# A change to a kernel

A Trainium2 kernel in raw Bass. Each change is traced through the code before it is run; then its result is given, and at the end why.

## The inputs

From the reference program:

~~~python
kernel_name = 'mk_flamingo_gated_d2_seqx_r8_2ea24b'
~~~

The reference program's inputs, by name, type and shape:

~~~text
x: float32 [32, 56, 128]
ctx_768: float32 [32, 1500, 96]
g_xattn: float32 [2]
g_ffn: float32 [2]
L0_xattn_ln1_g: float32 [128]
L0_xattn_ln1_b: float32 [128]
L0_xattn_ln2_g: float32 [96]
L0_xattn_ln2_b: float32 [96]
L0_xattn_Wq: float32 [128, 128]
L0_xattn_bq: float32 [128]
L0_xattn_Wk: float32 [96, 128]
L0_xattn_bk: float32 [128]
L0_xattn_Wv: float32 [96, 128]
L0_xattn_bv: float32 [128]
L0_xattn_Wo: float32 [128, 128]
L0_xattn_bo: float32 [128]
L0_ffn_k0: bool [256, 512]
L0_ffn_k1: bool [512, 512]
L0_ffn_k2: bool [512, 128]
L0_ffn_s0: float32 []
L0_ffn_s1: float32 []
L0_ffn_s2: float32 []
L1_xattn_Wq: float32 [128, 1024]
L1_xattn_Wk: float32 [96, 1024]
L1_xattn_Wv: float32 [96, 1024]
L1_xattn_Wo: float32 [1024, 128]
L1_xattn_bo: float32 [128]
L1_ffn_gate_kernel: float32 [128, 16]
L1_ffn_gate_bias: float32 [16]
L1_ffn_w_gate: float32 [16, 128, 64]
L1_ffn_w_up: float32 [16, 128, 64]
L1_ffn_w_down: float32 [16, 64, 128]
L1_ffn_sw_gate: float32 [128, 128]
L1_ffn_sw_up: float32 [128, 128]
L1_ffn_sw_down: float32 [128, 128]
~~~

## The kernel

This version passes the check below. Parts that the changes do not touch are left out, as marked.

~~~python
import concourse.bass as bass
from concourse import mybir
from contextlib import ExitStack
def flamingo_two_layer_kernel(nc, a, out):
    fp32, bf16, fp16, u8 = mybir.dt.float32, mybir.dt.bfloat16, mybir.dt.float16, mybir.dt.uint8
    ALU = mybir.AluOpType
    ACT = mybir.ActivationFunctionType
    AX = mybir.AxisListType
    NB, S, D = a["x"].shape
    NK, C = a["ctx_768"].shape[1:]
    C1 = C + 1
    TOK = NB * S
    G = 4
    GT = TOK // G
    GB = NB // G
    J = 12
    DJ = 8
    KP = NK // J
    H, DH = 16, 64
    HH = H // 2
    HQ = HH * S
    E0 = a["L0_xattn_Wq"].shape[1]
    MT = 112
    NT = GT // MT
    KC = NK // 3
    FF = a["L0_ffn_k1"].shape[0]
    FT = FF // 128
    NE = a["L1_ffn_w_gate"].shape[0]
    ME = a["L1_ffn_w_gate"].shape[2]
    NP = NE // 2
    EPS = 1e-05
    NREC = 7
    NPART = 3
    NGATE = 29
    STORE_AT = 2
    NU = NE // 2 + 1
    FILL_AT = (4, 5, 11, 12)
    FILL_EVAC = (7, 8, 14, 15)
    LEAD = 3
    ROW_AT = 8
    AHEAD = 7
    REDUCE_AT = AHEAD + 1
    ORDER = [NP] + list(range(NP))
    UN = 2 * J
    NATW = C1 + 1
    ctx = ExitStack()
    with ctx:
        def sb(name, shape, dt=fp32):
            return ctx.enter_context(nc.sbuf_tensor(name, shape, dt))
        def sem(name):
            return ctx.enter_context(nc.semaphore(name))
        def wait(eng, s, value):
            if not isinstance(value, int) or value > 0:
                eng.wait_ge(s, value)
        ps = ctx.enter_context(nc.psum_tensor("ps", [128, 8, 512], fp32))
        def bank16(n, dt):
            return ps[:, n, :].bitcast(dt)
        AU = sb("AU", [128, NB, 2, HQ])
# ... lines 59 to 63 left out
        xn = sb("xn", [128, TOK])
        work = sb("work", [128, 2 * J * C + 4 * (J * NATW // 2) + 4 * (J * 128 // 2) + 4 * HQ + 4 * (HQ // 2)])
        def carver(flat, at):
            pos = [at]
            def carve(words, dt=fp32, rows=128):
                v = flat[0:rows, pos[0]:pos[0] + words]
                pos[0] += words
                return v if dt == fp32 else v.bitcast(dt)
            return carve
        carve = carver(work[:, :], 0)
        raw = [carve(J * C, rows=KP) for _ in range(2)]
        nat_hi = [carve(J * NATW // 2, bf16, KP).rearrange("p (j c) -> p j c", j=J) for _ in range(2)]
        nat_lo = [carve(J * NATW // 2, fp16, KP).rearrange("p (j c) -> p j c", j=J) for _ in range(2)]
        T_hi = [carve(J * 64, bf16).rearrange("p (j k) -> p j k", j=J) for _ in range(2)]
        T_lo = [carve(J * 64, fp16).rearrange("p (j k) -> p j k", j=J) for _ in range(2)]
        P = [carve(HQ, rows=KP) for _ in range(4)]
        P_lo = [carve(HQ // 2, fp16, KP) for _ in range(4)]
        carve = carver(work[:, :], 0)
        un = [carve(GT) for _ in range(4)]
        ydm = carve(GT)
        fo = ydm
        tnh = [carve(GT) for _ in range(2)]
        zg = tnh
        zu = [carve(GT) for _ in range(2)]
        inter = [carve(GT) for _ in range(2)]
        combT = carve(GT // 2, bf16, NPART * NE)
        pairsel = carve(NE * ME // 2, bf16, NPART * NE)
        ost = carve(NT * 128, rows=MT).rearrange("p (t d) -> p t d", t=NT)
        gw = {n: carve(k, rows=MT) for n, k in dict(
            e1=256, sc=256, sfc=256, gt=1024, eq=1024, rank=64, sel=64, top=16, grank=16, gm=16,
            msk=64, w=64, ws=4, r=4, comb=64).items()}
        comb3w = carve(((NT - 1) * NE * NPART + 128) // 2, bf16, MT)
        comb3 = comb3w[:, 0:NT * NE * NPART].rearrange("p (t e k) -> p t e k", t=NT, e=NE)
        SLOT = 2 * HQ
        carve = carver(AUflat, 0)
# ... lines 99 to 153 left out
        sd = sb("sd", [2 * ME, D])
        rows = sb("rows", [1, 7 + NE])
        sc = sb("sc", [128, 7 + NE])
        sx = sb("sx", [128, 4])
        cols = sb("cols", [128, 10])
        ln1g, ln1b, ln2g, ln2b, bq0, bk0, bo0, bo1, bv0 = (cols[:, n:n + 1] for n in range(9))
        st = sb("st", [KP, J, 6])
        recip = xn[:, TOK - NB * 2 * HQ // 128:TOK]
        mx = sb("mx", [MT, NT, 3])
        mneg = sb("mneg", [MT, NT], bf16)
        mx0 = sb("mx0", [S, 3])
        mneg0 = sb("mneg0", [128, 1], bf16)
        names = """w_in const prep_pe prep_ev prep_misc gates
            ln_mean ln_xc ln_sq ln_var ln_ve ln_rs ln_bc ln_xn
            x1 q0 qT a0 a0hi a0lo
            stA smA rsA shA x2 x2s natA_hi natA_lo fillA fevA maxA redA negA mtA rowA qkA expA ploA pvA uA
            sumB invB sumD invD recB bcB unB oB oTB yB ybB xB xh xl h1 r1 hlo1 h2 r2 hlo2 h3 xB2 aq ahi alo zrow
            natC_hi natC_lo fillC fevC maxC redC negC mtC rowC qkC expC ploC pvC uC
            sel recD bcD unD yh ydD xD score lg ge gate cT cTs gu th zg zu cw moe dn fin tr ev out_done""".split()
        s = {n: sem("s_" + n) for n in names}
        s_rawA = [sem(f"s_rawA{n}") for n in range(4)]
        s_rawC = [sem(f"s_rawC{n}") for n in range(2)]
        ctx_v = a["ctx_768"].rearrange("b (p j) c -> b p (j c)", j=J)
        cvec = lambda n: a[n].rearrange("(p a) -> p a", a=1)
        rvec = lambda n: a[n].rearrange("(a p) -> a p", a=1)
        loads = [
            (xnat, a["x"].rearrange("b s d -> (b s) d").rearrange("(t p) d -> p t d", p=128)),
            (wq0[:, :], a["L0_xattn_Wq"]), (wk0[:, :], a["L0_xattn_Wk"]), (wv0[:, :], a["L0_xattn_Wv"]),
            (wo0[:, :], a["L0_xattn_Wo"]), (bv0, cvec("L0_xattn_bv")),
            (ln1g, cvec("L0_xattn_ln1_g")), (ln1b, cvec("L0_xattn_ln1_b")),
            (cols[0:C, 2:3], cvec("L0_xattn_ln2_g")), (cols[0:C, 3:4], cvec("L0_xattn_ln2_b")),
            (bq0, cvec("L0_xattn_bq")), (bk0, cvec("L0_xattn_bk")), (bo0, cvec("L0_xattn_bo")),
            (bo1, cvec("L1_xattn_bo")),
            (rows[:, 0:2], rvec("g_xattn")), (rows[:, 2:4], rvec("g_ffn")),
            (rows[:, 4:5], rvec("L0_ffn_s0")), (rows[:, 5:6], rvec("L0_ffn_s1")), (rows[:, 6:7], rvec("L0_ffn_s2")),
            (rows[:, 7:7 + NE], rvec("L1_ffn_gate_bias")),
        ]
        loads2 = [
            (wq1, a["L1_xattn_Wq"]), (wk1, a["L1_xattn_Wk"]), (wv1, a["L1_xattn_Wv"]),
            (wo1, a["L1_xattn_Wo"].rearrange("(t p) d -> p t d", p=128)),
            (k0u, a["L0_ffn_k0"].rearrange("(i p) f -> p i f", p=128)),
            (k1u, a["L0_ffn_k1"].rearrange("(i p) f -> p i f", p=128)),
            (k2u, a["L0_ffn_k2"].rearrange("(i p) f -> p i f", p=128)),
            (gk[:, :], a["L1_ffn_gate_kernel"]),
            (wg[:, :, :], a["L1_ffn_w_gate"].rearrange("e h m -> h e m")),
            (wu[:, :, :], a["L1_ffn_w_up"].rearrange("e h m -> h e m")),
            (wd[:, :, :], a["L1_ffn_w_down"].rearrange("(t e) m h -> (e m) t h", e=2)),
            (sg[:, :], a["L1_ffn_sw_gate"]), (su[:, :], a["L1_ffn_sw_up"]), (sd[:, :], a["L1_ffn_sw_down"]),
        ]
        NL = 16 * (len(loads) + len(loads2))
        def cols_of(g):
            return slice(g * GT, g * GT + GT) if isinstance(g, int) else bass.ds(g * GT, GT)
        def later(b, n):
            return not isinstance(b, int) or b + n < NB
        def stage_a_items(eng, body):
            for b in range(4):
                body(b, b)
            with eng.Fori(1, NB // 4 - 1) as i:
                for k in range(4):
                    body(4 * i + k, k)
            for b in range(NB - 4, NB):
                body(b, b % 4)
        def parts_of(width):
            return xn[:, 0:NPART * width].rearrange("p (n k) -> p n k", n=NPART)
        def truncated(v):
            return v.bitcast(bf16)[:, 1::2]
        block = ctx.enter_context(nc.Block())
        @block.sync
        def _(eng):
            for dst, src in loads:
                eng.dma_start(dst, src).then_inc(s["w_in"], 16)
            def load_a(b, k):
                wait(eng, s["natA_lo"], b - 3)
                eng.dma_start(raw[k], ctx_v[b]).then_inc(s_rawA[k], 16)
            for b in range(4):
                load_a(b, b)
            with eng.Fori(1, NB // 4) as i:
                for k in range(4):
                    load_a(4 * i + k, k)
            def rows_of(t, n):
                return t[C + n:C + n + 1, :].rearrange("a (p k) -> a p k", p=128)
            eng.wait_ge(s["uA"], NB)
            eng.dma_start(recip[:, 0:TOK // 128], rows_of(U0, 0)).then_inc(s["sumB"], 16)
            eng.wait_ge(s["recB"], NREC)
            for n in range(NPART):
                eng.dma_start(rows_of(U0, n), parts_of(TOK // 128)[:, n, :]).then_inc(s["invB"], 16)
            def load_c(b, k):
                wait(eng, s["natC_lo"], b - 1)
                eng.dma_start(raw[k], ctx_v[b]).then_inc(s_rawC[k], 16)
            eng.wait_ge(s["natA_lo"], NB)
            load_c(0, 0)
            load_c(1, 1)
            with eng.Fori(1, NB // 2) as i:
                for k in range(2):
                    load_c(2 * i + k, k)
            eng.wait_ge(s["uC"], 2 * NB)
            eng.dma_start(recip[:, :], rows_of(AUflat, 0)).then_inc(s["sumD"], 16)
            eng.wait_ge(s["recD"], NREC)
            for n in range(NPART):
                eng.dma_start(rows_of(AUflat, n), parts_of(2 * NB * HQ // 128)[:, n, :]).then_inc(s["invD"], 16)
            out_v = out.rearrange("b s d -> (b s) d").rearrange("(g t p) d -> g p t d", t=NT, p=MT)
            with eng.Fori(0, G) as g:
                eng.wait_ge(s["ev"], g + 1)
                eng.dma_start(out_v[g], ost).then_inc(s["out_done"], 16)
            eng.wait_ge(s["out_done"], 16 * G)
        @block.gpsimd
        def _(eng):
            n = 0
            for t, v in ((ones, 1.0), (mean_w, 1.0 / D), (nhalf, -0.5)):
                eng.memset(t[:, :], v).then_inc(s["const"], 1)
                n += 1
            for t in (idf, idb, idh):
                eng.memset(t[:, :], 0.0).then_inc(s["const"], 1)
                n += 1
            eng.memset(lower[:, :, :], 1.0).then_inc(s["const"], 1)
            eng.memset(spread[:, :], 0.0).then_inc(s["const"], 1)
            for k in range(4):
                eng.memset(nat_hi[k][:, :, C:C1], 1.0).then_inc(s["const"], 1)
                eng.memset(nat_lo[k][:, :, C:C1], 0.0).then_inc(s["const"], 1)
            for k in range(2):
                eng.memset(T_hi[k], 0.0).then_inc(s["const"], 1)
                eng.memset(T_lo[k], 0.0).then_inc(s["const"], 1)
            eng.memset(mneg0[:, :], 0.0).then_inc(s["const"], 1)
            eng.memset(A0_hi[:, TOK:TOK + 128], 0.0).then_inc(s["const"], 1)
            n += 1 + 1 + 12 + 2
            eng.wait_ge(s["const"], n)
            for t in (idf, idb, idh):
                eng.affine_select(out=t[:, :], in_=t[:, :], compare_op=ALU.not_equal, fill=1.0,
                                  base=0, pattern=[[-1, 128]], channel_multiplier=1).then_inc(s["const"], 1)
            eng.affine_select(out=spread[:, :], in_=spread[:, :], compare_op=ALU.is_ge, fill=1.0,
                              base=C - 1, pattern=[[0, C]], channel_multiplier=-1).then_inc(s["const"], 1)
            eng.affine_select(out=lower[:, :, :], in_=lower[:, :, :], compare_op=ALU.is_ge, fill=0.0,
                              base=-1, pattern=[[1, NE], [-1, NE]], channel_multiplier=0)\
               .then_inc(s["const"], 1)
            def layer_norms(k):
                for g in range(G):
                    eng.wait_ge(s["ln_ve"], G * k + g + 1)
                    eng.tensor_tensor(rstd[:, g, :], rstd[:, g, :], nhalf[0:MT, :].to_broadcast([MT, NT]), ALU.pow)\
                       .then_inc(s["ln_rs"], 1)
            layer_norms(0)
            layer_norms(1)
            def rstd_a(b, k):
                eng.wait_ge(s["smA"], 7 * b + 7)
                v = sm[k % 2][:, 4, :]
                eng.tensor_tensor(v, v, nhalf[0:KP, :].to_broadcast([KP, J]), ALU.pow).then_inc(s["rsA"], 1)
            def low_part(b, k, hi, lo):
                src = raw[k].rearrange("p (j c) -> p j c", j=J)
                eng.wait_ge(hi, b + 1)
                eng.tensor_tensor(nat_lo[k][:, :, 0:C], src, nat_hi[k][:, :, 0:C], ALU.subtract)\
                   .then_inc(lo, 1)
            def low_a(b, k):
                low_part(b, k, s["natA_hi"], s["natA_lo"])
            def body_a(b, k):
                if later(b, 2):
                    low_a(b + 2, (k + 2) % 4)
                if later(b, 4):
                    rstd_a(b + 4, k)
# ... lines 311 to 329 left out
            eng.wait_ge(s["pvC"], UN * NB)
            eng.memset(pairsel, 1.0).then_inc(s["sel"], 1)
            eng.wait_ge(s["sel"], 1)
            eng.affine_select(out=pairsel, in_=pairsel, compare_op=ALU.is_ge, fill=0.0,
                              base=0, pattern=[[-NPART, NE], [0, ME]], channel_multiplier=1)\
               .then_inc(s["sel"], 1)
            eng.wait_ge(s["sel"], 2)
            eng.affine_select(out=pairsel, in_=pairsel, compare_op=ALU.is_ge, fill=0.0,
                              base=NPART - 1, pattern=[[NPART, NE], [0, ME]], channel_multiplier=-1)\
               .then_inc(s["sel"], 1)
            eng.wait_ge(s["sel"], 3)
            layer_norms(4)
        @block.scalar
        def _(eng):
            for dst, src in loads2:
                eng.dma_start(dst, src).then_inc(s["w_in"], 16)
            eng.wait_ge(s["w_in"], NL)
            eng.activation(rows[:, 0:4], rows[:, 0:4], ACT.Tanh).then_inc(s["gates"], 1)
            def layer_norms(k):
                for g in range(G):
                    eng.wait_ge(s["ln_xc"], G * k + g + 1)
                    eng.activation(sqv[:, cols_of(g)], xc[:, cols_of(g)], ACT.Square).then_inc(s["ln_sq"], 1)
            layer_norms(0)
            layer_norms(1)
            for g in range(G):
                eng.wait_ge(s["q0"], g + 1)
                eng.activation(qT[:, cols_of(g)], ps[:, 4 + g, 0:GT], ACT.Identity, bias=bq0).then_inc(s["qT"], 1)
            for g in range(G):
                eng.wait_ge(s["a0"], g + 1)
                eng.activation(A0_hi[0:C1, cols_of(g)], ps[0:C1, g, 0:GT], ACT.Copy).then_inc(s["a0hi"], 1)
            def fill_evac(src_bank, q, k, sig):
                T, dt = (T_hi, bf16) if q < 2 else (T_lo, fp16)
                src = bank16(src_bank, dt)[0:C1, 0:6 * 128].rearrange("p (j k) -> p j k", j=6)
                eng.activation(T[k][0:C1, 6 * (q % 2):6 * (q % 2) + 6, 0:KP], src[:, :, 0:KP], ACT.Copy)\
                   .then_inc(sig, 1)
            def high_part(k, sig):
                eng.activation(nat_hi[k][:, :, 0:C], raw[k].rearrange("p (j c) -> p j c", j=J), ACT.Copy)\
                   .then_inc(sig, 1)
            def fill_a(b, k, quarters):
                for q in quarters:
                    eng.wait_ge(s["fillA"], 4 * b + q + 1)
                    fill_evac((4, 7)[q % 2], q, k % 2, s["fevA"])
            def normalise(b, k):
                eng.wait_ge(s["shA"], b + 1)
                v, src = sm[k % 2], raw[k].rearrange("p (j c) -> p j c", j=J)
                for j in range(DJ, J):
                    ins = eng.activation(src[:, j, :], src[:, j, :], ACT.Identity, bias=v[:, 5, j:j + 1],
                                         scale=v[:, 4, j:j + 1])
                ins.then_inc(s["x2s"], 1)
            def high_a(b, k):
                eng.wait_ge(s["x2"], b + 1)
                eng.wait_ge(s["x2s"], b + 1)
                high_part(k, s["natA_hi"])
# ... lines 383 to 408 left out
            for g in range(G):
                eng.wait_ge(s["yB"], g + 1)
                eng.activation(yb[:, cols_of(g)], ps[:, g, 0:GT], ACT.Identity, bias=bo0).then_inc(s["ybB"], 1)
            layer_norms(2)
            for g in range(G):
                eng.wait_ge(s["ln_xn"], 2 * G + g + 1)
                eng.activation(xh[:, cols_of(g)], xn[:, cols_of(g)], ACT.Copy).then_inc(s["xh"], 1)
            def relus(g, bank, tiles, done, sig, scale):
                for m in range(FT):
                    eng.wait_ge(done, FT * g + m + 1)
                    eng.activation(tiles[:, m, :], ps[:, bank + m, 0:GT], ACT.Relu, scale=scale).then_inc(sig, 1)
# ... lines 420 to 433 left out
            def u_evac(b, h):
                eng.wait_ge(s["pvC"], UN * b + J * (h + 1))
                eng.activation(AU[0:C1, b, h, :], ps[0:C1, 3 + h, 0:HQ], ACT.Copy).then_inc(s["uC"], 1)
            def high_c(b, k):
                eng.wait_ge(s_rawC[k], 16 * (b // 2) + 16 if isinstance(b, int) else b * 8 + (16 - 8 * k))
                wait(eng, s["pvC"], UN * (b - 1))
                high_part(k, s["natC_hi"])
            def body_c(b, k, first, last):
                for u in range(UN):
                    slot = u % 4
# ... lines 444 to 467 left out
            with eng.Fori(0, G) as g:
                eng.wait_ge(s["yh"], H * g + H)
                eng.activation(ydm, ps[:, 4, 0:GT], ACT.Identity, bias=bo1).then_inc(s["ydD"], 1)
            layer_norms(4)
            eng.wait_ge(s["lg"], 1)
            eng.activation(gw["e1"], ps[0:MT, 6, 0:G * NT * NE], ACT.Exp, scale=-1.0).then_inc(s["ge"], 1)
            def store(g):
                eng.wait_ge(s["tr"], g + 1)
                eng.activation(ost, ps[0:MT, 6, :].rearrange("p (t d) -> p t d", t=NT), ACT.Copy)\
                   .then_inc(s["ev"], 1)
            def experts(g, first):
                for i in range(NU):
                    eng.wait_ge(s["gu"], NU * g + max(i, 1) + 1)
                    eng.activation(tnh[i % 2], ps[:, 3 * (i % 2), 0:GT], ACT.Tanh, scale=0.5)\
                       .then_inc(s["th"], 1)
                    if i == 1:
                        eng.wait_ge(s["cT"], g + 1)
                        eng.activation(combT, bank16(6, bf16)[0:NPART * NE, 0:GT], ACT.Copy).then_inc(s["cTs"], 1)
                    if i == STORE_AT + 1 and not first:
                        store(g - 1)
                if not first:
                    eng.wait_ge(s["out_done"], 16 * g)
            experts(0, True)
            with eng.Fori(1, G) as g:
                experts(g, False)
            store(G - 1)
        @block.vector
        def _(eng):
            eng.wait_ge(s["w_in"], NL)
            ev = [0]
            def take():
                eng.wait_ge(s["prep_pe"], ev[0] + 1)
                ev[0] += 1
                return ps[:, ev[0] % 2, :]
            for t in range(4):
                n = min(4, 14 - 4 * t)
                eng.tensor_copy(xT[:, 512 * t:512 * t + 128 * n], take()[:, 0:128 * n]).then_inc(s["prep_ev"], 1)
            eng.tensor_copy(sc[:, :], take()[:, 0:7 + NE]).then_inc(s["prep_ev"], 1)
            eng.tensor_tensor(bvA[:, :], take()[:, 0:1], bv0, ALU.add).then_inc(s["prep_ev"], 1)
            eng.tensor_scalar(wvA[:, :], wv0[:, :], cols[0:C, 2:3], None, ALU.mult).then_inc(s["prep_misc"], 1)
            b = take()
            eng.tensor_scalar(wkA[:, C:C1], b[:, 0:1], bk0, float(E0) ** -0.5, ALU.add, ALU.mult)\
               .then_inc(s["prep_ev"], 1)
            eng.tensor_scalar(wk0[:, :], wk0[:, :], cols[0:C, 2:3], None, ALU.mult).then_inc(s["prep_misc"], 1)
            eng.tensor_scalar(wkA[:, 0:C], take()[:, 0:C], float(E0) ** -0.5, None, ALU.mult)\
               .then_inc(s["prep_ev"], 1)
            for dst, width in ((wqT, 128), (wkT, C), (wvT, C)):
                for t in range(HH // 4):
                    v = take()[:, 0:512].rearrange("p (t c) -> p t c", t=4)
                    eng.tensor_copy(dst[:, 4 * t:4 * t + 4, :], v[:, :, 0:width]).then_inc(s["prep_ev"], 1)
            for t in range(H // 4):
                v = take()[:, :].rearrange("p (t c) -> p t c", t=4)
                h0 = 8 * (t % 2) + t // 2
                eng.tensor_scalar(Mh[:, h0:h0 + 7:2, :], v[:, :, 0:C], float(DH) ** -0.5, None, ALU.mult)\
                   .then_inc(s["prep_ev"], 1)
            for t in range(H // 4):
                v = take()[0:C, :].rearrange("p (t c) -> p t c", t=4)
                h0 = 8 * (t % 2) + t // 2
                eng.tensor_copy(Nh[:, h0:h0 + 7:2, :], v).then_inc(s["prep_ev"], 1)
            eng.tensor_tensor(w0[:, :], k0u[:, 0, :], k0u[:, 1, :], ALU.subtract).then_inc(s["prep_misc"], 1)
            eng.tensor_scalar(w1[:, :, :], k1u, 2.0, -1.0, ALU.mult, ALU.add).then_inc(s["prep_misc"], 1)
            eng.tensor_scalar(w2[:, :, :], k2u, 2.0, -1.0, ALU.mult, ALU.add).then_inc(s["prep_misc"], 1)
            eng.wait_ge(s["prep_ev"], 5)
            eng.tensor_scalar(sx[:, 0:1], sc[:, 4:5], 4.0, None, ALU.mult).then_inc(s["prep_misc"], 1)
            eng.tensor_scalar(sx[:, 1:2], sc[:, 5:6], 2.0, None, ALU.mult).then_inc(s["prep_misc"], 1)
            eng.tensor_tensor(sx[:, 2:3], sc[:, 2:3], sc[:, 6:7], ALU.mult).then_inc(s["prep_misc"], 1)
            eng.wait_ge(s["prep_ev"], ev[0])
            eng.wait_ge(s["prep_misc"], 8)
            def layer_norms(k, src, src_ready=None):
                for g in range(G):
                    eng.wait_ge(s["ln_mean"], G * k + g + 1)
                    eng.tensor_tensor(xc[:, cols_of(g)], src[:, cols_of(g)], ps[:, g, 0:GT], ALU.subtract)\
                       .then_inc(s["ln_xc"], 1)
                for g in range(G):
                    eng.wait_ge(s["ln_var"], G * k + g + 1)
                    eng.tensor_scalar(rstd[:, g, :], ps[0:MT, 4 + g, 0:NT], EPS, None, ALU.add)\
                       .then_inc(s["ln_ve"], 1)
                for g in range(G):
                    eng.wait_ge(s["ln_bc"], G * k + g + 1)
                    eng.tensor_tensor(xn[:, cols_of(g)], xc[:, cols_of(g)], ps[:, g, 0:GT], ALU.mult)\
                       .then_inc(s["ln_xn"], 1)
# ... lines 549 to 558 left out
            def stats(b, k, chunks):
                if chunks[0] == 0:
                    eng.wait_ge(s_rawA[k], 16 * (b // 4) + 16 if isinstance(b, int) else b * 4 + (16 - 4 * k))
                src = raw[k].rearrange("p (j c) -> p j c", j=J)
                for j in chunks:
                    eng.bn_stats(st[:, j, :], src[:, j, :]).then_inc(s["stA"], 1)
                if chunks[-1] < J - 1:
                    return
# ... lines 567 to 575 left out
                eng.tensor_scalar(v[:, 4, :], v[:, 2, :], 1.0 / C, EPS, ALU.mult, ALU.add).then_inc(s["smA"], 1)
                eng.tensor_scalar(v[:, 0, :], v[:, 0, :], 0.5, None, ALU.mult).then_inc(s["smA"], 1)
                eng.wait_ge(s["smA"], 7 * b + 6)
                eng.tensor_tensor(v[:, 4, :], v[:, 4, :], v[:, 3, :], ALU.add).then_inc(s["smA"], 1)
# ... lines 580 to 588 left out
            def maxima_a(b):
                for c in range(3):
                    eng.wait_ge(s["maxA"], 3 * b + c + 1)
                    eng.tensor_reduce(mx0[:, c:c + 1], ps[0:S, 5 + c % 2, 0:KC], AX.X, ALU.max)\
                       .then_inc(s["redA"], 1)
                eng.wait_ge(s["redA"], 3 * b + 3)
                wait(eng, s["mtA"], b)
                eng.tensor_reduce(mneg0[0:S, :], mx0[:, :], AX.X, ALU.max, negate=True).then_inc(s["negA"], 1)
            def row_a(b):
                eng.wait_ge(s["mtA"], b + 1)
                row = A0_hi[C:C1, bass.ds(b * S, S)]
                eng.tensor_tensor(row, bank16(2, bf16)[0:1, 0:S], row, ALU.add).then_inc(s["rowA"], 1)
# ... lines 601 to 655 left out
            def low_parts(g, at, ready, sig):
                for m in range(FT):
                    eng.wait_ge(ready, FT * g + m + 1)
                    eng.tensor_tensor(hlo[at][:, m, :], hf[at][:, m, :], hf[at][:, m, :].bitcast(bf16)[:, 1:2 * GT:2],
                                      ALU.subtract).then_inc(sig, 1)
# ... lines 661 to 678 left out
            def maximum(b, n):
# ... lines 680 to 685 left out
                if n % J == J - 1:
                    g = 2 * b + n // J
                    eng.wait_ge(s["redC"], UN * b + n + 1)
                    wait(eng, s["mtC"], g)
                    eng.tensor_reduce(mneg[:, :], mx[:, :, :], AX.X, ALU.max, negate=True).then_inc(s["negC"], 1)
            def row_c(b, h):
                eng.wait_ge(s["mtC"], 2 * b + h + 1)
                eng.tensor_copy(AUhi[C:C1, b, h, 0:HQ], bank16(7, bf16)[0:1, 0:HQ]).then_inc(s["rowC"], 1)
            def body_c(b, k, last):
                for u in range(UN):
                    slot = u % 4
# ... lines 697 to 717 left out
            def residual(g):
                eng.wait_ge(s["ydD"], g + 1)
                eng.scalar_tensor_tensor(xT[:, cols_of(g)], ydm, sc[:, 1:2], xT[:, cols_of(g)], ALU.mult, ALU.add)\
                   .then_inc(s["xD"], 1)
            def head_values(g, first):
                bs = bass.ds(g * GB, GB)
                for h in range(H):
                    at = (h % HH) * S
                    n = H * g + h
                    eng.wait_ge(s["bcD"], n + 1)
                    if h >= 4 or not first:
                        eng.wait_ge(s["yh"], n - 3)
                    eng.tensor_tensor(un[h % 4][0:C, :].rearrange("p (b q) -> p b q", b=GB),
                                      AU[0:C, bs, h // HH, at:at + S],
                                      ps[0:C, h % 4, 0:GT].rearrange("p (b q) -> p b q", b=GB), ALU.mult)\
                       .then_inc(s["unD"], 1)
                    if h == 2 and not first:
                        residual(g - 1)
# ... lines 736 to 739 left out
            residual(G - 1)
            eng.wait_ge(s["xD"], G)
            layer_norms(4, xT)
            eng.wait_ge(s["ge"], 1)
            eng.tensor_scalar(gw["e1"], gw["e1"], 1.0, None, ALU.add).then_inc(s["score"], 1)
            eng.wait_ge(s["score"], 1)
            eng.reciprocal(gw["sc"], gw["e1"]).then_inc(s["score"], 1)
            eng.wait_ge(s["score"], 2)
            eng.tensor_tensor(gw["sfc"].rearrange("p (t e) -> p t e", e=NE),
                              gw["sc"].rearrange("p (t e) -> p t e", e=NE),
                              sc[0:MT, 7:7 + NE].unsqueeze(1).to_broadcast([MT, G * NT, NE]), ALU.add)\
               .then_inc(s["score"], 1)
            eng.wait_ge(s["score"], 3)
            def routing(g, step):
                n0 = NGATE * g
# ... lines 755 to 758 left out
                def done(ins):
                    n[0] += 1
                    ins.then_inc(s["gate"], 1)
                    eng.wait_ge(s["gate"], n0 + n[0])
                def pairs(v, k, m):
                    v = v.rearrange("p (k m) -> p k m", k=k)
                    sh = [MT, k, m, m]
                    gt, eq = (gw[x][:, 0:k * m * m].rearrange("p (k e j) -> p k e j", k=k, e=m) for x in ("gt", "eq"))
                    return v.unsqueeze(2).to_broadcast(sh), v.unsqueeze(3).to_broadcast(sh), gt, eq
                def compare(v, k, m):
                    other, own, gt, eq = pairs(v, k, m)
                    done(eng.tensor_tensor(gt, other, own, ALU.is_gt))
                    done(eng.tensor_tensor(eq, other, own, ALU.is_equal))
                def combine(v, k, m):
                    _, _, gt, eq = pairs(v, k, m)
                    low = lower[:, 0:m, 0:m].unsqueeze(1).to_broadcast([MT, k, m, m])
                    done(eng.tensor_tensor(eq, eq, low, ALU.mult))
                    done(eng.tensor_tensor(gt, gt, eq, ALU.add))
                def count(v, rank, k, m):
                    done(eng.tensor_reduce(rank.rearrange("p (k m) -> p k m", k=k), pairs(v, k, m)[2], AX.X, ALU.add))
# ... lines 779 to 783 left out
                    done(eng.scalar_tensor_tensor(gw["sel"], gw["rank"], 1.5, sfc, ALU.is_lt, ALU.mult))
# ... lines 785 to 807 left out
                    for k in range(NPART):
                        done(eng.tensor_copy(comb3[:, :, :, k], te(gw["comb"])))
                        if k + 1 < NPART:
                            done(eng.tensor_tensor(te(gw["comb"]), te(gw["comb"]), comb3[:, :, :, k], ALU.subtract))
            def experts(g, last):
                for i, p in enumerate(ORDER):
                    m = NU * g + i
                    bg, bu, bc = 3 * (i % 2), 3 * (i % 2) + 1, 3 * (i % 2) + 2
                    eng.wait_ge(s["th"], m + 1)
                    eng.scalar_tensor_tensor(zg[i % 2], tnh[i % 2], 1.0, ps[:, bg, 0:GT], ALU.add, ALU.mult)\
                       .then_inc(s["zg"], 1)
                    eng.wait_ge(s["zg"], m + 1)
                    if p == NP:
                        eng.scalar_tensor_tensor(inter[i % 2], ps[:, bu, 0:GT], 0.5, zg[i % 2], ALU.mult, ALU.mult)\
                           .then_inc(s["moe"], 1)
                    else:
                        eng.scalar_tensor_tensor(zu[i % 2], ps[:, bu, 0:GT], 0.5, zg[i % 2], ALU.mult, ALU.mult)\
                           .then_inc(s["zu"], 1)
                        eng.wait_ge(s["zu"], NP * g + i)
                        eng.wait_ge(s["cw"], NP * g + i)
                        if i >= 2:
                            eng.wait_ge(s["dn"], m - 1)
                        eng.tensor_tensor(inter[i % 2], zu[i % 2], ps[:, bc, 0:GT], ALU.mult).then_inc(s["moe"], 1)
                    if not last and i < NU - 1:
                        routing(g + 1, i)
                if not last:
                    eng.wait_ge(s["cT"], g + 1)
                    routing(g + 1, NU - 1)
                eng.wait_ge(s["dn"], NU * g + NU)
                eng.scalar_tensor_tensor(fo, ps[:, 7, 0:GT], sc[:, 3:4], xT[:, cols_of(g)],
                                         ALU.mult, ALU.add).then_inc(s["fin"], 1)
            eng.memset(comb3w[:, NT * NE * NPART:], 0.0).then_inc(s["score"], 1)
            for step in range(NU):
                routing(0, step)
            with eng.Fori(0, G - 1) as g:
                experts(g, False)
            experts(G - 1, True)
        @block.tensor
        def _(eng):
            eng.wait_ge(s["w_in"], NL)
            eng.wait_ge(s["const"], 27)
            n = [0]
            def give():
                n[0] += 1
                wait(eng, s["prep_ev"], n[0] - 2)
                return ps[:, n[0] % 2, :]
            for t in range(4):
                b = give()
                for i in range(4 * t, min(4 * t + 4, 14)):
                    mm = eng.transpose(b[:, 128 * (i - 4 * t):128 * (i - 4 * t) + 128], xnat[:, i, :], idf[:, :])
                mm.then_inc(s["prep_pe"], 1)
            eng.wait_ge(s["gates"], 1)
            eng.matmul(give()[:, 0:7 + NE], ones[0:1, :], rows[:, :], start=True, stop=True)\
               .then_inc(s["prep_pe"], 1)
            eng.matmul(give()[:, 0:1], wv0[:, :], cols[0:C, 3:4], start=True, stop=True)\
               .then_inc(s["prep_pe"], 1)
            eng.matmul(give()[:, 0:1], wk0[:, :], cols[0:C, 3:4], start=True, stop=True)\
               .then_inc(s["prep_pe"], 1)
            eng.wait_ge(s["prep_misc"], 2)
            eng.transpose(give()[:, 0:C], wk0[:, :], idf[0:C, 0:C]).then_inc(s["prep_pe"], 1)
            for src, rows_ in ((wq1, 128), (wk1, C), (wv1, C)):
                for t in range(HH // 4):
                    b = give()
                    for i in range(4):
                        at = (4 * t + i) * 128
                        mm = eng.transpose(b[:, 128 * i:128 * i + rows_], src[:, at:at + 128], idf[0:rows_, 0:rows_])
                    mm.then_inc(s["prep_pe"], 1)
            eng.wait_ge(s["prep_ev"], 14)
            for left, right, width, rows_ in ((wqT, wkT, C, 128), (wvT, wo1, 128, C)):
                for t in range(H // 4):
                    b = give()
                    for i in range(4):
                        h = 8 * (t % 2) + t // 2 + 2 * i
                        r = slice(DH * (h % 2), DH * (h % 2) + DH)
                        mm = eng.matmul(b[0:rows_, 128 * i:128 * i + width], left[r, h // 2, :], right[r, h // 2, :],
                                        start=True, stop=True)
                    mm.then_inc(s["prep_pe"], 1)
            eng.wait_ge(s["prep_ev"], n[0])
            def layer_norms(k, src, ready, count):
                for g in range(G):
                    wait(eng, ready, count + g)
                    eng.matmul(ps[:, g, 0:GT], mean_w[:, :], src[:, cols_of(g)], start=True, stop=True)\
                       .then_inc(s["ln_mean"], 1)
                for g in range(G):
                    eng.wait_ge(s["ln_sq"], G * k + g + 1)
                    for t in range(NT):
                        at = GT * g + MT * t
                        mm = eng.matmul(ps[0:MT, 4 + g, t:t + 1], sqv[:, at:at + MT], mean_w[:, 0:1],
                                        start=True, stop=True)
                    mm.then_inc(s["ln_var"], 1)
                for g in range(G):
                    eng.wait_ge(s["ln_rs"], G * k + g + 1)
                    for t in range(NT):
                        mm = eng.matmul(ps[:, g, MT * t:MT * t + MT], rstd[:, g, t:t + 1].to_broadcast([MT, 128]),
                                        idf[0:MT, 0:MT], start=True, stop=True)
                    mm.then_inc(s["ln_bc"], 1)
# ... lines 904 to 913 left out
            def fill(dst_bank, q, k, sig):
                src, ident, dt = (nat_hi[k], idb, bf16) if q < 2 else (nat_lo[k], idh, fp16)
                dst = bank16(dst_bank, dt)
                for i in range(6):
                    mm = eng.transpose(dst[0:C1, 128 * i:128 * i + KP], src[:, 6 * (q % 2) + i, 0:C1],
                                       ident[0:KP, 0:KP])
                mm.then_inc(sig, 1)
            def scores(dst, T, j, hi, lo, sig):
                eng.matmul(dst, T_hi[T][0:C1, j, :], hi, start=True, stop=False)
                eng.matmul(dst, T_lo[T][0:C1, j, :], hi, start=False, stop=False)
                mm = eng.matmul(dst, T_hi[T][0:C1, j, :], lo, start=False, stop=True)
                if sig is not None:
                    mm.then_inc(sig, 1)
            def values(dst, k, j, slot, c0, width, sig):
                hi = P[slot].bitcast(bf16)[:, 2 * c0 + 1:2 * (c0 + width):2]
                eng.matmul(dst, nat_hi[k][:, j, 0:C1], hi, start=(j == 0), stop=False)
# ... lines 930 to 934 left out
            def fill_a(b, k, quarters):
                for q in quarters:
                    eng.wait_ge(s["natA_hi" if q < 2 else "natA_lo"], b + 1)
                    wait(eng, s["fevA"], 4 * b + q - 1)
                    fill((4, 7)[q % 2], q, k, s["fillA"])
            def maximum_a(b, k, c):
                eng.wait_ge(s["fevA"], 4 * b + (1 if c == 0 else 2))
                wait(eng, s["redA"], 3 * b + max(c - 1, 0))
                eng.matmul(ps[:, 5 + c % 2, 0:KC], A0_hi[0:C1, bass.ds(b * S, 128)],
                           T_hi[k % 2][0:C1, 4 * c:4 * c + 4, 0:KP], start=True, stop=True).then_inc(s["maxA"], 1)
            def shift_a(b):
                eng.wait_ge(s["negA"], b + 1)
                wait(eng, s["rowA"], b)
                eng.transpose(bank16(2, bf16)[0:1, 0:128], mneg0[:, :], idb[:, :]).then_inc(s["mtA"], 1)
            def scores_a(b, k, u):
                wait(eng, s["expA"], 2 * b + u - 1)
                for i in range(6):
                    cs = bass.ds(b * S, S)
                    scores(ps[:, u, S * i:S * i + S], k % 2, 6 * u + i, A0_hi[0:C1, cs], A0_lo[0:C1, cs],
                           s["qkA"] if i == 5 else None)
            def values_a(b, k, u):
                if u == 0:
                    wait(eng, s["uA"], b)
                eng.wait_ge(s["ploA"], 2 * b + u + 1)
                for i in range(6):
                    values(ps[0:C1, 3, 0:S], k, 6 * u + i, 2 * (k % 2) + u, S * i, S,
                           s["pvA"] if 6 * u + i == J - 1 else None)
# ... lines 962 to 995 left out
            for g in range(G):
                eng.wait_ge(s["oTB"], g + 1)
                eng.matmul(ps[:, g, 0:GT], wo0[:, :], qT[:, cols_of(g)], start=True, stop=True).then_inc(s["yB"], 1)
            layer_norms(2, xT, s["xB"], 1)
            def first(g):
# ... lines 1001 to 1003 left out
                for m in range(FT):
                    w = w0[:, 128 * m:128 * m + 128]
                    eng.matmul(ps[:, m, 0:GT], w, xh[:, cols_of(g)], start=True, stop=False)
                    eng.matmul(ps[:, m, 0:GT], w, xl[:, cols_of(g)], start=False, stop=True).then_inc(s["h1"], 1)
            def second(g):
                x, lo = hf[g % 2], hlo[g % 2]
# ... lines 1010 to 1039 left out
            def layer1_queries(g):
                for h in range(H):
                    if h >= 8 or not isinstance(g, int):
                        eng.wait_ge(s["alo"], H * g + h - 7)
                    eng.matmul(ps[0:C, h % 8, 0:GT], Mh[:, h, :], xn[:, cols_of(g)], start=True, stop=True)\
                       .then_inc(s["aq"], 1)
# ... lines 1046 to 1048 left out
            def fill_c(b, q, k):
                if q % 2 == 0:
                    eng.wait_ge(s["natC_hi" if q == 0 else "natC_lo"], b + 1)
                wait(eng, s["fevC"], 4 * b + q)
                fill(7, q, k, s["fillC"])
            def maximum(b, k, n):
                h, t, c = n // J, n // 3 % NT, n % 3
                if n == 0:
                    eng.wait_ge(s["fevC"], 4 * b + 2)
                wait(eng, s["redC"], UN * b + n - 1)
                eng.matmul(ps[0:MT, 5 + n % 2, 0:KC], AUhi[0:C, b, h, MT * t:MT * t + MT],
                           T_hi[k][0:C, 4 * c:4 * c + 4, 0:KP], start=True, stop=True).then_inc(s["maxC"], 1)
# ... lines 1061 to 1068 left out
            def qk(b, k, u):
                h, j = u // J, u % J
                if j == 0:
                    eng.wait_ge(s["rowC"], 2 * b + h + 1)
                    eng.wait_ge(s["fevC"], 4 * b + 4)
                wait(eng, s["expC"], UN * b + u - 2)
                scores(ps[:, u % 3, 0:HQ], k, j, AUhi[0:C1, b, h, 0:HQ], AUlo[0:C1, b, h, HQ:2 * HQ], s["qkC"])
            def body_c(b, k, last):
                for u in range(UN):
                    h, j = u // J, u % J
# ... lines 1079 to 1110 left out
            eng.wait_ge(s["invD"], 16 * NPART)
            eng.wait_ge(s["sel"], 3)
            def spread_row(g, h):
                n = H * g + h
                if h >= 4 or not isinstance(g, int) or g > 0:
                    eng.wait_ge(s["unD"], n - 3)
                at = (h % HH) * S
                part = AUhi[0:C + NPART, bass.ds(g * GB, GB), h // HH, 2 * at + 1:2 * (at + S):2]
                eng.matmul(ps[0:C, h % 4, 0:GT], spread[:, :], part, start=True, stop=True).then_inc(s["bcD"], 1)
            def heads(g, first, last):
                for h in range(H):
                    if h + 2 < H:
                        spread_row(g, h + 2)
                    elif not last:
                        spread_row(g + 1, h + 2 - H)
                    if h == 0 and not first:
                        eng.wait_ge(s["ydD"], g)
                    eng.wait_ge(s["unD"], H * g + h + 1)
                    eng.matmul(ps[:, 4, 0:GT], Nh[:, h, :], un[h % 4][0:C, :], start=(h == 0), stop=(h == H - 1))\
                       .then_inc(s["yh"], 1)
            spread_row(0, 0)
            spread_row(0, 1)
            heads(0, True, False)
            with eng.Fori(1, G - 1) as g:
                heads(g, False, False)
            heads(G - 1, False, True)
            layer_norms(4, xT, s["xD"], 1)
            eng.wait_ge(s["ln_xn"], 5 * G)
            for g in range(G):
                for t in range(NT):
                    at = GT * g + MT * t
                    mm = eng.matmul(ps[0:MT, 6, NE * (NT * g + t):NE * (NT * g + t) + NE], xn[:, at:at + MT], gk[:, :],
                                    start=True, stop=True)
            mm.then_inc(s["lg"], 1)
            def gate_up(g, i, free):
                p = ORDER[i]
                if free is not None:
                    eng.wait_ge(s["moe"], free)
                wgp = wg[:, 2 * p:2 * p + 2, :].rearrange("d e m -> d (e m)") if p < NP else sg[:, :]
                wup = wu[:, 2 * p:2 * p + 2, :].rearrange("d e m -> d (e m)") if p < NP else su[:, :]
                eng.matmul(ps[:, 3 * (i % 2), 0:GT], wgp, xn[:, cols_of(g)], start=True, stop=True)
                eng.matmul(ps[:, 3 * (i % 2) + 1, 0:GT], wup, xn[:, cols_of(g)], start=True, stop=True)\
                   .then_inc(s["gu"], 1)
            def weights(i):
                eng.matmul(ps[:, 3 * (i % 2) + 2, 0:GT], pairsel[:, 128 * ORDER[i]:128 * ORDER[i] + 128], combT,
                           start=True, stop=True).then_inc(s["cw"], 1)
            def turn_result(g):
                eng.wait_ge(s["fin"], g + 1)
                for t in range(NT):
                    mm = eng.transpose(ps[0:MT, 6, 128 * t:128 * t + 128], fo[:, MT * t:MT * t + MT], idf[:, :])
                mm.then_inc(s["tr"], 1)
            def experts(g, first, last):
                eng.wait_ge(s["gate"], NGATE * (g + 1))
                if first:
                    eng.wait_ge(s["ge"], 1)
                for t in range(NT):
                    at = NPART * NE * t
                    mm = eng.transpose(bank16(6, bf16)[:, MT * t:MT * t + MT], comb3w[:, at:at + 128], idb[0:MT, 0:MT])
                mm.then_inc(s["cT"], 1)
                for i, p in enumerate(ORDER):
                    if i + 2 < NU:
                        gate_up(g, i + 2, NU * g + i + 1)
                    if i == 0:
                        eng.wait_ge(s["cTs"], g + 1)
                        weights(1)
                    if i + 2 < NU:
                        weights(i + 2)
                    elif i == NU - 2 and not last:
                        gate_up(g + 1, 1, NU * g + i + 1)
                    if i == 0 and not first:
                        eng.wait_ge(s["fin"], g)
                    eng.wait_ge(s["moe"], NU * g + i + 1)
                    eng.matmul(ps[:, 7, 0:GT], wd[:, p, :] if p < NP else sd[:, :], inter[i % 2],
                               start=(i == 0), stop=(i == NP)).then_inc(s["dn"], 1)
                    if i == STORE_AT and not first:
                        turn_result(g - 1)
                if not last:
                    gate_up(g + 1, 0, NU * g + NU)
                if not first:
                    eng.wait_ge(s["ev"], g)
            gate_up(0, 1, None)
            gate_up(0, 0, None)
            experts(0, True, False)
            with eng.Fori(1, G - 1) as g:
                experts(g, False, False)
            experts(G - 1, False, True)
            turn_result(G - 1)
_INS = ['x', 'ctx_768', 'g_xattn', 'g_ffn', 'L0_xattn_ln1_g', 'L0_xattn_ln1_b', 'L0_xattn_ln2_g',
        'L0_xattn_ln2_b', 'L0_xattn_Wq', 'L0_xattn_bq', 'L0_xattn_Wk', 'L0_xattn_bk', 'L0_xattn_Wv',
        'L0_xattn_bv', 'L0_xattn_Wo', 'L0_xattn_bo', 'L0_ffn_k0', 'L0_ffn_k1', 'L0_ffn_k2', 'L0_ffn_s0',
# ... lines 1201 to 1203 left out
_SHAPE = (32, 56, 128)
def kernel(**inputs):
# ... lines 1206 to 1211 left out
    for name in _INS:
# ... lines 1213 to 1216 left out
        args[name] = nc.dram_tensor(f"in_{name}_dram", v.shape, _mybir.dt.from_np(v.dtype),
                                    kind="ExternalInput").ap()
    out = nc.dram_tensor("out_0_dram", _SHAPE, _mybir.dt.float32, kind="ExternalOutput").ap()
# ... lines 1220 to 1223 left out
~~~

## The check

Each version is built for the chip and then run in the instruction-level simulator with its race detector on. The run must end, and the outputs must be finite and agree with the reference within bounds. A version can fail by a data race, a semaphore race, a deadlock, NaN or inf, wrong values, a read of memory that it has not written, or a refusal by the build. The simulator fills memory that was never written with NaN and refuses most reads of bytes that still belong to an earlier tile.

## Change 1, to the kernel above

~~~diff
--- before.py
+++ after.py
@@ -83,7 +83,7 @@
         ydm = carve(GT)
         fo = ydm
         tnh = [carve(GT) for _ in range(2)]
-        zg = tnh
+        zg = un[0:2]
         zu = [carve(GT) for _ in range(2)]
         inter = [carve(GT) for _ in range(2)]
         combT = carve(GT // 2, bf16, NPART * NE)
@@ -163,13 +163,13 @@
         mneg = sb("mneg", [MT, NT], bf16)
         mx0 = sb("mx0", [S, 3])
         mneg0 = sb("mneg0", [128, 1], bf16)
-        names = """w_in const prep_pe prep_ev prep_misc gates
+        names = """w_in w1_in w2_in const prep_pe prep_ev prep_misc gates
             ln_mean ln_xc ln_sq ln_var ln_ve ln_rs ln_bc ln_xn
             x1 q0 qT a0 a0hi a0lo
             stA smA rsA shA x2 x2s natA_hi natA_lo fillA fevA maxA redA negA mtA rowA qkA expA ploA pvA uA
             sumB invB sumD invD recB bcB unB oB oTB yB ybB xB xh xl h1 r1 hlo1 h2 r2 hlo2 h3 xB2 aq ahi alo zrow
             natC_hi natC_lo fillC fevC maxC redC negC mtC rowC qkC expC ploC pvC uC
-            sel recD bcD unD yh ydD xD score lg ge gate cT cTs gu th zg zu cw moe dn fin tr ev out_done""".split()
+            sel recD bcD unD yh ydD xD score lg ge gate cT cTs gt up th zg zu cw moe dn fin tr ev out_done""".split()
         s = {n: sem("s_" + n) for n in names}
         s_rawA = [sem(f"s_rawA{n}") for n in range(4)]
         s_rawC = [sem(f"s_rawC{n}") for n in range(2)]
@@ -194,13 +194,14 @@
             (k0u, a["L0_ffn_k0"].rearrange("(i p) f -> p i f", p=128)),
             (k1u, a["L0_ffn_k1"].rearrange("(i p) f -> p i f", p=128)),
             (k2u, a["L0_ffn_k2"].rearrange("(i p) f -> p i f", p=128)),
+        ]
+        loads3 = [
             (gk[:, :], a["L1_ffn_gate_kernel"]),
             (wg[:, :, :], a["L1_ffn_w_gate"].rearrange("e h m -> h e m")),
             (wu[:, :, :], a["L1_ffn_w_up"].rearrange("e h m -> h e m")),
             (wd[:, :, :], a["L1_ffn_w_down"].rearrange("(t e) m h -> (e m) t h", e=2)),
             (sg[:, :], a["L1_ffn_sw_gate"]), (su[:, :], a["L1_ffn_sw_up"]), (sd[:, :], a["L1_ffn_sw_down"]),
         ]
-        NL = 16 * (len(loads) + len(loads2))
         def cols_of(g):
             return slice(g * GT, g * GT + GT) if isinstance(g, int) else bass.ds(g * GT, GT)
         def later(b, n):
@@ -342,8 +343,10 @@
         @block.scalar
         def _(eng):
             for dst, src in loads2:
-                eng.dma_start(dst, src).then_inc(s["w_in"], 16)
-            eng.wait_ge(s["w_in"], NL)
+                eng.dma_start(dst, src).then_inc(s["w1_in"], 16)
+            for dst, src in loads3:
+                eng.dma_start(dst, src).then_inc(s["w2_in"], 16)
+            eng.wait_ge(s["w_in"], 16 * len(loads))
             eng.activation(rows[:, 0:4], rows[:, 0:4], ACT.Tanh).then_inc(s["gates"], 1)
             def layer_norms(k):
                 for g in range(G):
@@ -477,7 +480,7 @@
                    .then_inc(s["ev"], 1)
             def experts(g, first):
                 for i in range(NU):
-                    eng.wait_ge(s["gu"], NU * g + max(i, 1) + 1)
+                    eng.wait_ge(s["gt"], NU * g + max(i, 1) + 1)
                     eng.activation(tnh[i % 2], ps[:, 3 * (i % 2), 0:GT], ACT.Tanh, scale=0.5)\
                        .then_inc(s["th"], 1)
                     if i == 1:
@@ -493,7 +496,7 @@
             store(G - 1)
         @block.vector
         def _(eng):
-            eng.wait_ge(s["w_in"], NL)
+            eng.wait_ge(s["w_in"], 16 * len(loads))
             ev = [0]
             def take():
                 eng.wait_ge(s["prep_pe"], ev[0] + 1)
@@ -524,6 +527,7 @@
                 v = take()[0:C, :].rearrange("p (t c) -> p t c", t=4)
                 h0 = 8 * (t % 2) + t // 2
                 eng.tensor_copy(Nh[:, h0:h0 + 7:2, :], v).then_inc(s["prep_ev"], 1)
+            eng.wait_ge(s["w1_in"], 16 * len(loads2))
             eng.tensor_tensor(w0[:, :], k0u[:, 0, :], k0u[:, 1, :], ALU.subtract).then_inc(s["prep_misc"], 1)
             eng.tensor_scalar(w1[:, :, :], k1u, 2.0, -1.0, ALU.mult, ALU.add).then_inc(s["prep_misc"], 1)
             eng.tensor_scalar(w2[:, :, :], k2u, 2.0, -1.0, ALU.mult, ALU.add).then_inc(s["prep_misc"], 1)
@@ -817,6 +821,7 @@
                     eng.scalar_tensor_tensor(zg[i % 2], tnh[i % 2], 1.0, ps[:, bg, 0:GT], ALU.add, ALU.mult)\
                        .then_inc(s["zg"], 1)
                     eng.wait_ge(s["zg"], m + 1)
+                    eng.wait_ge(s["up"], NU * g + max(i, 1) + 1)
                     if p == NP:
                         eng.scalar_tensor_tensor(inter[i % 2], ps[:, bu, 0:GT], 0.5, zg[i % 2], ALU.mult, ALU.mult)\
                            .then_inc(s["moe"], 1)
@@ -844,7 +849,7 @@
             experts(G - 1, True)
         @block.tensor
         def _(eng):
-            eng.wait_ge(s["w_in"], NL)
+            eng.wait_ge(s["w_in"], 16 * len(loads))
             eng.wait_ge(s["const"], 27)
             n = [0]
             def give():
@@ -865,6 +870,7 @@
                .then_inc(s["prep_pe"], 1)
             eng.wait_ge(s["prep_misc"], 2)
             eng.transpose(give()[:, 0:C], wk0[:, :], idf[0:C, 0:C]).then_inc(s["prep_pe"], 1)
+            eng.wait_ge(s["w1_in"], 16 * len(loads2))
             for src, rows_ in ((wq1, 128), (wk1, C), (wv1, C)):
                 for t in range(HH // 4):
                     b = give()
@@ -1136,21 +1142,28 @@
             heads(G - 1, False, True)
             layer_norms(4, xT, s["xD"], 1)
             eng.wait_ge(s["ln_xn"], 5 * G)
+            eng.wait_ge(s["w2_in"], 16 * len(loads3))
             for g in range(G):
                 for t in range(NT):
                     at = GT * g + MT * t
                     mm = eng.matmul(ps[0:MT, 6, NE * (NT * g + t):NE * (NT * g + t) + NE], xn[:, at:at + MT], gk[:, :],
                                     start=True, stop=True)
             mm.then_inc(s["lg"], 1)
-            def gate_up(g, i, free):
+            def gate_up(g, i, before):
                 p = ORDER[i]
-                if free is not None:
-                    eng.wait_ge(s["moe"], free)
                 wgp = wg[:, 2 * p:2 * p + 2, :].rearrange("d e m -> d (e m)") if p < NP else sg[:, :]
                 wup = wu[:, 2 * p:2 * p + 2, :].rearrange("d e m -> d (e m)") if p < NP else su[:, :]
-                eng.matmul(ps[:, 3 * (i % 2), 0:GT], wgp, xn[:, cols_of(g)], start=True, stop=True)
+                if before is not None:
+                    eng.wait_ge(s["zg"], NU * before[0] + before[1] + 1)
+                eng.matmul(ps[:, 3 * (i % 2), 0:GT], wgp, xn[:, cols_of(g)], start=True, stop=True)\
+                   .then_inc(s["gt"], 1)
+                if before is not None:
+                    if before[1] == 0:
+                        eng.wait_ge(s["moe"], NU * before[0] + 1)
+                    else:
+                        eng.wait_ge(s["zu"], NP * before[0] + before[1])
                 eng.matmul(ps[:, 3 * (i % 2) + 1, 0:GT], wup, xn[:, cols_of(g)], start=True, stop=True)\
-                   .then_inc(s["gu"], 1)
+                   .then_inc(s["up"], 1)
             def weights(i):
                 eng.matmul(ps[:, 3 * (i % 2) + 2, 0:GT], pairsel[:, 128 * ORDER[i]:128 * ORDER[i] + 128], combT,
                            start=True, stop=True).then_inc(s["cw"], 1)
@@ -1169,23 +1182,23 @@
                 mm.then_inc(s["cT"], 1)
                 for i, p in enumerate(ORDER):
                     if i + 2 < NU:
-                        gate_up(g, i + 2, NU * g + i + 1)
+                        gate_up(g, i + 2, (g, i))
+                    elif i == NU - 2 and not last:
+                        gate_up(g + 1, 1, (g, i))
                     if i == 0:
                         eng.wait_ge(s["cTs"], g + 1)
                         weights(1)
-                    if i + 2 < NU:
-                        weights(i + 2)
-                    elif i == NU - 2 and not last:
-                        gate_up(g + 1, 1, NU * g + i + 1)
                     if i == 0 and not first:
                         eng.wait_ge(s["fin"], g)
                     eng.wait_ge(s["moe"], NU * g + i + 1)
                     eng.matmul(ps[:, 7, 0:GT], wd[:, p, :] if p < NP else sd[:, :], inter[i % 2],
                                start=(i == 0), stop=(i == NP)).then_inc(s["dn"], 1)
+                    if i + 2 < NU:
+                        weights(i + 2)
                     if i == STORE_AT and not first:
                         turn_result(g - 1)
                 if not last:
-                    gate_up(g + 1, 0, NU * g + NU)
+                    gate_up(g + 1, 0, (g, NU - 1))
                 if not first:
                     eng.wait_ge(s["ev"], g)
             gate_up(0, 1, None)
~~~

### Trace

**Step 1. Hunks.**
- `zg = un[0:2]`: the gated product leaves `tnh` for the first two head buffers in `work`.
- `names`: adds `w1_in`, `w2_in`; replaces `gu` by `gt` and `up`.
- `loads2` is split; `loads3` holds `gk, wg, wu, wd, sg, su, sd`; `NL` goes.
- Scalar: `loads2` signals `w1_in`, `loads3` signals `w2_in`; it waits only for `loads`.
- Scalar `experts` waits on `gt`.
- Vector: first wait reduced; `w1_in` wait before `w0`; `up` wait after the `zg` wait.
- Tensor: first wait reduced; `w1_in` before the `wq1` transposes; `w2_in` before the logits.
- `gate_up`: separate waits for the gate bank (`zg`) and the up bank (`moe` or `zu`).
- Tensor `experts`: `gate_up(g + 1, 1, ...)` moves up, `weights(i + 2)` moves behind the down matmul.

**Step 2. First reads of the loads.** Does anything read `loads2` or `loads3` bytes before their semaphore is full? Printed readers of `wq1, wk1, wv1` are the transposes after the tensor engine's `w1_in` wait. `wo1` comes later on that engine. `k0u, k1u, k2u` are read by vector after its own `w1_in` wait. `gk`, `wg`, `wu`, `wd`, `sg`, `su`, `sd` are read by the tensor engine after `w2_in`. The early reads (`xnat`, `wv0`, `wk0`, `cols`, `rows`) are all in `loads`, and 20 transfers give 320, the full count. The Trainium skill's DMA page says only the full count means that all the data has landed; each of the three waits asks for a full total.

**Step 3. Writes into buffers still being loaded.** Can vector's early writes hit a `loads2` destination? Before its `w1_in` wait it writes `xT, sc, bvA, wvA, wkA, wk0`, then `wqT` onward only from PSUM that the tensor engine filled after `w1_in`. The destinations of `loads2` are read after those early writes in the passing order too, so sharing bytes would have destroyed them there. The same holds for `loads3`, whose data is read last. Scalar's next work, `layer_norms(0)`, waits for `ln_xc`, which vector gives only after `w1_in`. Some carvings are left out; the argument needs only the order of reads.

**Step 4. Numbers.** `gw["gt"]` of 1024 words with NT = 4 gives NE = 16, so NP = 8 and NU = 9. `i` runs 0..8. Even `i` use banks 0, 1, 2; odd use 3, 4, 5. GT = 448.

**Step 5. `gt` and `up` counts.** In group 0 the issue order is item 1, item 0, then 2..8. Scalar waits 2, 2, 3, ..., 9. In group g item 1 is increment 9g+1 and item 0 is 9g+2; `max(i, 1) + 1` gives 9g+2 for both. Vector's `up` wait has the same values. Item 8 of group g comes at trip 6, before item 1 of g+1 at trip 7, so the totals stay at nine per group.

**Step 6. Gate bank.** May `gate_up(g, i + 2)` overwrite bank `3*(i%2)` under a reader? Its readers are the Tanh and the `zg` operation. Vector waits `th` before `zg`, and the matmul waits for `zg >= 9g+i+1`. Trip 0: 9g+1. Trip 7 for the next group's item 1: 9g+8. After trip 8: 9g+9, covering item 8 in bank 0. That wait also frees `tnh[i%2]` before scalar refills it.

**Step 7. Up bank.** At i = 0 the reader is the shared expert's `inter` operation, which signals `moe`; the wait is 9g+1. For i = 1..8 the reader signals `zu`, eight per group, and the wait is 8g+i: 8g+7 for item 7 and 8g+8 for item 8. Each matches the reader exactly.

**Step 8. Weights bank.** `weights(i + 2)` now follows the wait `moe >= 9g+i+1`, and item i's read of bank `bc` signals that `moe`. `weights(1)` writes bank 5 at trip 0; its last reader, item 7 of the previous group, was covered by that group's down wait. Vector's `cw` wait 8g+i meets weights 1..8 in order.

**Step 9. `zg` in `un`.** Do the head matmuls still read `un[0]` or `un[1]`? The last `yh` is awaited by scalar before `ydD`, then vector's `residual(G - 1)` and all of `layer_norms(4)` follow. Shapes agree: 128 by 448 fp32. The operand change leaves only one PSUM input per `scalar_tensor_tensor`.

**Step 10. Reuse within vector.** The old chain ordered everything behind `moe(i)`; now `th(i+2)` rests on `zg(i)` only. Can `zg(i+2)` overwrite `zg[i%2]` while it is read? The reader is `zu(i)`, whose completion is awaited by `eng.wait_ge(s["zu"], NP * g + i)`. For i = 0 the reader is `inter(0)`; next come `zg(1)` and its completion wait, before `zg(2)`. The skill's PSUM page calls vector's queue strict FIFO, so `zg(1)` complete stands behind `inter(0)`.

The same applies to `zu[i%2]`: `inter(i)` reads it, then `zg(i+1)` and `zu(i+1)` are each awaited before `zu(i+2)` writes. The read-after-write pairs `zg` into `zu` and `zu` into `inter` keep explicit waits.

**Step 11. `inter`, `combT`, bank 7.** `inter` at i >= 2 still waits for `dn >= 9g+i-1`, item i-2's matmul. Items 0 and 1 are covered by the group-end `dn` wait. `combT` is rewritten after the next group's `cT`, and every `weights` precedes that on the tensor queue, whose matmuls complete in program order according to the skill. `fin` still guards bank 7.

**Step 12. Deadlock.** Trip 0: `gate_up(2)` needs `zg(0)`, which needs `th(0)` and two gate matmuls already issued; `moe(0)` needs `up >= 2`, issued as well. Then `cTs` needs scalar's item 1, whose gate is issued. `moe(1)` needs `weights(1)`, issued just before the trip's down wait.

Middle trip 3: `gate_up(5)` needs `zu(3)`; vector must first finish `inter(2)`, needing `cw` of 2 (trip 0) and `dn(0)` (trip 0). Both are earlier. Trip 7: `zu(7)` needs up 7 from trip 5; `inter(6)` needs weights 6 from trip 4 and `dn(4)`. After trip 8 `zg(8)` and `zu(8)` precede the `moe(8)` already awaited. `routing` is partly left out; the printed `cT` wait before its last step is met at the group's start.

**Step 13. Forecast.** No fault is found in the printed lines. The riskiest new access is `zg[0]` written at i = 2 without a wait on `moe(0)`; `eng.wait_ge(s["zg"], m + 1)` at i = 1, on an in-order queue, closes it. The early start before `loads3` lands is closed by the `w2_in` wait. The version is expected to pass.

Verdict before the run: it passes the check (chance of passing: 88 in 100).

### Result

The version passed the check.

## Why change 1 passed

A near version failed with a data race:

~~~text
RaceCondition: Single-core race (core 0)
WRITE(work) without proper synchronization with prior op READ(work) which is DVE instruction #3111, but this WRITE is only synchronized with DVE instructions through #3110.
Prior Instruction I-4023 : DVE TensorScalarPtr wait:S[s_up]>=R[DVE_tmp_4020] out=[dt.float32@work_set+4032:[[10416, 128], [1, 448]]] in=[dt.float32@ps_set+512:[[4096, 128], [1, 448]], 0.5, dt.float32@work_set+2240:[[10416, 128], [1, 448]]] op0=AluOpType.mult reverse0=False op1=AluOpType.mult reverse1=False apply_transpose=False is_tensor_scalar_addr=False is_scalar_tensor_tensor=True is_tensor_tensor_scan=False negate_second_output=False  update:S[s_moe]++1
[cut]
~~~

From that version to this one:

~~~diff
--- before.py
+++ after.py
@@ -84,5 +84,5 @@
         fo = ydm
         tnh = [carve(GT) for _ in range(2)]
-        zg = tnh
+        zg = un[0:2]
         zu = [carve(GT) for _ in range(2)]
         inter = [carve(GT) for _ in range(2)]
~~~

The easiest place to break is `tnh[0]`. In this change scalar's Tanh for item 2 waits on `gt`, and that gate matmul waits only for `zg >= 9g+1`, not for `moe`. So every reader of `tnh[0]` must be finished when `zg` is signalled.

With `zg = un[0:2]` that holds. Vector's Tanh-times-gate operation is the only reader of `tnh[i % 2]`, and it signals `zg` itself.

The near version has `zg = tnh`. Its message names the `moe` operation of item 0 as the prior READ: the input at `work_set+2240` is `tnh[0]` (4*448 for `un`, 448 for `ydm`), and the output at 4032 is `inter[0]`. The WRITE is covered only through #3110, likely the `zg` operation, while the reader is #3111. The writer is cut off; it is likely the item 2 Tanh. Before the change, `gate_up` waited for `moe` ahead of the gate matmul, which protected the same alias.

In the new place, `un[0]` is read and rewritten by vector alone during the expert loop; the head matmuls that read it earlier are finished (step 9). The `zg` completion wait of item 1 stands between `inter(0)` and `zg(2)`, and the skill page gives VectorE a strict FIFO queue. The rule comes from the code and the message: a semaphore frees a buffer only if its increment follows the last reader.

On a chip. No chip run of this version is shown, and a pass in the simulator leaves that open.

The trace in hindsight. The forecast was right. Steps 6 and 10 decided it: the `zg` wait frees `tnh`, and the readers of `zg` are ordered on vector's own queue. Step 9 found the head matmuls finished with `un`.

Step 8 is false at one trip: "item i's read of bank `bc` signals that `moe`". Item 0 takes the `p == NP` branch and never reads `bc`; bank 2's previous reader is item 8 of the group before, covered by that group's `moe >= 9g+9` wait. The conclusion stands.

The left-out carvings in step 3 and `routing` in step 12 remain unread; the pass settles both doubts for the simulator only.

To carry over. When a change lets a producer restart on an earlier semaphore, list every reader of each buffer it refills, aliases included, and check that the new semaphore's increment follows all of them: raised by the last of them or, for a compute reader, by a later compute instruction on that reader's engine, or behind a wait or an explicit drain that covers them.
